# A change to a kernel

A Trainium2 kernel in raw Bass. Each change is traced through the code before it is run; then its result is given, and at the end why.

## The inputs

From the reference program:

~~~python
kernel_name = 'mk_xattn_ffn_d2_seqx_r8_659a2a'
~~~

The reference program's inputs, by name, type and shape:

~~~text
x: float32 [16, 56, 256]
ctx_2048: float32 [16, 1500, 256]
L0_xattn_Wq: float32 [256, 256]
L0_xattn_bq: float32 [256]
L0_xattn_Wkv: float32 [256, 512]
L0_xattn_bkv: float32 [512]
L0_xattn_Wp: float32 [256, 256]
L0_xattn_bp: float32 [256]
L0_ffn_gate_w: float32 [256, 32]
L0_ffn_wg: float32 [32, 256, 96]
L0_ffn_wu: float32 [32, 256, 96]
L0_ffn_wd: float32 [32, 96, 256]
L0_ffn_sg: float32 [256, 192]
L0_ffn_su: float32 [256, 192]
L0_ffn_sd: float32 [192, 256]
L1_xattn_decay: float32 []
L1_xattn_W_in: float32 [256, 256]
L1_xattn_b_in: float32 [256]
L1_xattn_W_out: float32 [256, 256]
L1_xattn_b_out: float32 [256]
L1_xattn_gamma: float32 [256]
L1_xattn_beta: float32 [256]
L1_ffn_router_w: float32 [8, 256]
L1_ffn_w1: float32 [8, 352, 256]
L1_ffn_w2: float32 [8, 256, 176]
~~~

## The kernel

This version passes the check below. Parts that the changes do not touch are left out, as marked.

~~~python
import math
from contextlib import ExitStack
import concourse.bass as bass
from concourse import mybir
BATCH, SEQ, DIM = 16, 56, 256
TOK = BATCH * SEQ
LCTX = 1500
NKEY = BATCH * LCTX
HEADS, HDIM = 16, 16
P = 128
NC = DIM // P
TT = 2 * SEQ
# ... lines 13 to 15 left out
KT = 125
GEN = 4
NGEN = NKEY // (KT * GEN)
# ... lines 19 to 23 left out
QB = P
NQB = TOK // QB
# ... lines 26 to 52 left out
QMAX = 127.0
EPS = 1e-5
LOG255 = math.log(255.0)
TINY = 1e-8
def build(nc, t):
# ... lines 58 to 62 left out
    def semaphore(name):
# ... lines 64 to 70 left out
    def two(name):
        return [semaphore(f"{name}{u}") for u in range(2)]
    def sbuf(st, name, shape, dt=f32):
        return st.enter_context(nc.sbuf_tensor(name, shape, dt))
    def psum(st, name, shape, dt=f32):
# ... lines 76 to 79 left out
    def dve_done(ins):
        ins.then_inc(dve_wrote, 1)
        dve.wait_ge(dve_wrote, 1).then_inc(dve_wrote, -1)
# ... lines 83 to 98 left out
    def bcast(vec, n):
        return vec.rearrange("(a n) -> a n", a=1).to_broadcast([n, vec.shape[0]])
    def halves_of(w):
        return w.rearrange("(c p) n -> p c n", p=P)
    ident = sbuf(ctx, "ident", [P, P])
    ident_b = sbuf(ctx, "ident_b", [P, P], bf16)
    resid = sbuf(ctx, "resid", [TT, NTT, DIM])
    v_scale = sbuf(ctx, "v_scale", [KT, DIM])
    summary = sbuf(ctx, "summary", [BATCH, DIM])
    v_inv = sbuf(ctx, "v_inv", [KT, DIM])
    v_amax = sbuf(ctx, "v_amax", [KT, DIM])
    av = sbuf(ctx, "av", [P, HALF])
    hT = sbuf(ctx, "hT", [P, NC, TOK])
    wp = sbuf(ctx, "wp", [P, NC, DIM])
    unit_max = sbuf(ctx, "unit_max", [QB, NQB, NCH * NPIECE])
# ... lines 114 to 127 left out
    sq = sbuf(key_st, "sq", [QB, NQB, HEADS])
    run_max = sbuf(key_st, "run_max", [QB, NQB])
    shift = sbuf(key_st, "shift", [QB, NQB])
    shift_parts = sbuf(key_st, "shift_parts", [QB, NQB, SROWS], bf16)
# ... lines 132 to 137 left out
    def constants():
        ident_ready, ident_b_ready = semaphore("ident_ready"), semaphore("ident_b_ready")
        def pool_program():
            pool_done(pool.memset(ident[:, :], 0.0))
            pool.affine_select(out=ident[:, :], in_=ident[:, :], compare_op=ALU.not_equal, fill=1.0, base=0,
                               pattern=[[-1, P]], channel_multiplier=1).then_inc(ident_ready, 1)
        def dve_program():
            dve.wait_ge(ident_ready, 1).then_inc(ident_ready, -1)
            dve.tensor_copy(ident_b[:, :], ident[:, :]).then_inc(ident_b_ready, 1)
# ... lines 147 to 155 left out
    class LayerNorm:
# ... lines 157 to 172 left out
        def normal(self, tiles):
            std = self.std[:, tiles[0]:tiles[-1] + 1]
            dve.wait_ge(self.std_ready, 1).then_inc(self.std_ready, -1)
            dve_done(dve.reciprocal(std, std))
            for i in tiles:
                last = dve.tensor_scalar(self.h[:, i, :], self.x[:, i, :], self.mv[:, i, 0:1], self.std[:, i:i + 1],
                                         ALU.subtract, ALU.mult)
# ... lines 180 to 188 left out
    def transpose_tokens(h, ps):
        for c in range(NC):
            for i in range(NTT):
                last = pe.transpose(ps[:, 2 * c + i // TPH, (i % TPH) * TT:(i % TPH + 1) * TT],
                                    h[:, i, c * P:(c + 1) * P], ident[0:TT, 0:TT])
        return last
    def copy_transposed(hT, ps):
        for c in range(NC):
            last = act.activation(hT[:, c, :].rearrange("p (b n) -> p b n", b=2), ps[:, 2 * c:2 * c + 2, 0:HALF], ACT.Copy)
# ... lines 198 to 239 left out
    def head_max(h1):
        dve_done(dve.tensor_reduce(run_max[:, :], unit_max[:, :, :], axis=AX.X, op=ALU.max))
        dve_done(dve.tensor_tensor(shift[:, :], run_max[:, :],
                                   sq[:, :, bass.ds(h1, 1)].rearrange("p b o -> p (b o)"), ALU.mult))
        dve_done(dve.tensor_scalar(shift[:, :], shift[:, :], -1.0, LOG255, ALU.mult, ALU.add))
# ... lines 245 to 252 left out
    def scaled_values(h, half):
# ... lines 254 to 256 left out
        pool_done(pool.tensor_tensor(part, part,
                                     v_inv[:, bass.ds(h * HDIM, HDIM)].rearrange("p (o d) -> p o d", o=1)
                                     .to_broadcast([KT, VTILES, HDIM]), ALU.mult))
# ... lines 260 to 265 left out
    def keys_and_values():
        st = ExitStack()
        home = e_home[:, :, :, :].rearrange("p s g n -> p (s g n)")
        cx = [home[:, u * NC * GK:(u + 1) * NC * GK].rearrange("p (c n) -> p c n", c=NC) for u in range(3)]
        lo = 3 * NC * GK
# ... lines 271 to 290 left out
        TB = HEADS * TBATCH // P
        PT = PARTS * HEADS * TBATCH
        t_home = sbuf(st, "t_home", [P, PT + PARTS * TB * KT], bf16)
        t_parts = [x.rearrange("p (r h t) -> p r h t", r=PARTS, h=HEADS) for x in (
            sbuf(st, "t_parts0", [KT, PT], bf16)[:, :], t_home[0:KT, 0:PT])]
        t_rows_sb = t_home[:, PT:].rearrange("p (r b k) -> p r b k", r=PARTS, k=KT)
        t_rest = sbuf(st, "t_rest", [KT, GEN, HEADS])
        GROUPS = NTT * HEADS
        q = t_home[0:TT, 0:2 * NTT * DIM].bitcast(f32)
        h = q.rearrange("p (t n) -> p t n", n=DIM)
        kh = k_home
        q_parts = kh[0:TT, 0:NTT * NROWS]
        lo = NTT * NROWS
        q_rows_sb = [kh[:, lo + u * TOK:lo + (u + 1) * TOK] for u in range(2)]
        lo += 2 * TOK
        wq = kh[:, lo:lo + 2 * NC * DIM].bitcast(f32).rearrange("p (c n) -> p c n", c=NC)
        lo += 2 * NC * DIM
        q_amax, q_sc = (kh[0:TT, lo + i * 2 * GROUPS:lo + (i + 1) * 2 * GROUPS].bitcast(f32) for i in range(2))
        q0_in = sbuf(st, "q0_in", [TT, NTT, PARTS, HDIM], bf16)
        norm = LayerNorm(st, resid, h, "q")
# ... lines 311 to 319 stand in the diff
        q0_turned = ps1[0].bitcast(bf16)[0:HROWS, 0:TOK]
        psp = ps_q[0:TT, :, :].rearrange("p b (i n) -> p (b i) n", n=DIM)
        wq_landed, h_ready, h_turned, hT_ready, q_ready, q_kept, sc_ready, sc_stored = (
            semaphore(n) for n in ("wq_landed", "hq_ready", "hq_turned", "hTq_ready", "q_ready", "q_kept",
                                   "q_sc_ready", "q_sc_stored"))
        q_stored = two("q_stored")
        ints_ready, qv_ready, qh_ready, qr_ready, qm_ready, ql_ready, q0_ready, q0_in_ready, q0_made = (
            semaphore(n) for n in ("q_ints_ready", "q_values_ready", "q_high_ready", "q_rest_ready", "q_mid_ready",
                                   "q_low_ready", "q0_ready", "q0_in_ready", "q0_made"))
        q_copied, qi_ready, qs_ready = (semaphore(n) for n in ("q_copied", "q_inverse_ready", "q_scaled_ready"))
        rows_kept, rows_used = semaphore("rows_kept"), semaphore("rows_used")
        chunk_stored, sq_landed, decay_landed = (semaphore(n) for n in ("chunk_stored", "sq_landed", "decay_landed"))
        v_amax_ready, v_turned, v_most_ready, v_all_ready, v_inv_ready, scales_ready, home_free = (
            semaphore(n) for n in ("v_amax_ready", "v_turned", "v_most_ready", "v_all_ready", "v_inv_ready",
                                   "scales_ready", "home_free"))
        s_full, s_free, t_copied, t_out = (semaphore(n) for n in ("s_full", "s_free", "t_copied", "t_out"))
        wkv_landed, bk_landed, bv_landed, bias_ready = (
            semaphore(n) for n in ("wkv_landed", "bk_landed", "bv_landed", "k_bias_ready"))
        cx_ld, cx_free = ([semaphore(f"{n}{u}") for u in range(3)] for n in ("cx_ld", "cx_free"))
        k_full, k_free, v_full, v_free = (semaphore(n) for n in ("k_full", "k_free", "v_full", "v_free"))
# ... lines 340 to 343 left out
        high_ready, rest_ready = semaphore("high_ready"), semaphore("rest_ready")
        mid_ready, low_ready = semaphore("mid_ready"), semaphore("low_ready")
        parts_free, rows_full, turn_free, rows_copied = (
            semaphore(n) for n in ("parts_free", "rows_full", "turn_free", "rows_copied"))
# ... lines 348 to 352 left out
        def per_group(x):
            return x.rearrange("p (g o) -> p g o", o=1).to_broadcast([TT, GROUPS, HDIM])
# ... lines 355 to 362 left out
        def per_head(x, count):
            return x.rearrange("p t (h o) -> p t h o", o=1).to_broadcast([KT, count, HEADS, HDIM])
# ... lines 365 to 367 left out
        def in_stage(n):
            return 0 <= n < NGEN
        def first_bank(n, b):
            if n < NGEN - 4:
                return ps1[(n * NQB + b) % 2]
            return (ps1[0], ps1[1], ps_k[0], ps_k[1])[((n - NGEN + 4) * NQB + b) % 4]
# ... lines 374 to 379 left out
        def sp_program():
# ... lines 381 to 391 left out
            for n in range(NGEN):
                sp.wait_ge(cx_free[n % 3], 1).then_inc(cx_free[n % 3], -1)
                if n + 3 < NGEN:
                    load_ctx(n + 3)
                if n % 2 == 1:
# ... lines 397 to 400 left out
                    if g == NGEN // 2 - 1:
# ... lines 402 to 413 left out
        def pe_program():
# ... lines 415 to 454 left out
            def pieces(n):
                def piece(b):
                    if not in_stage(n) or b >= NQB:
# ... lines 458 to 467 left out
            def project_queries():
                pe.wait_ge(wq_landed, 16).then_inc(wq_landed, -16)
                pe.wait_ge(hT_ready, 1).then_inc(hT_ready, -1)
                for i in range(NTT):
                    pe.matmul(psp[:, i, :], ones[:, 0:TT], bias[:, DIM:], start=True, stop=False)
                    for c in range(NC):
                        last = pe.matmul(psp[:, i, :], hT[:, c, i * TT:(i + 1) * TT], wq[:, c, :], start=False,
# ... lines 475 to 485 left out
                    pe.wait_ge(ql_ready, 1).then_inc(ql_ready, -1)
                ps = pst[turned.next()].rearrange("p b k -> p (b k)")
                pe.wait_ge(turn_free, 1).then_inc(turn_free, -1)
                for i in range(NTT):
                    last = pe.transpose(ps[:, i * TT:(i + 1) * TT], q_parts[:, i * NROWS + b * P:i * NROWS + (b + 1) * P],
                                        ident_b[0:TT, 0:TT])
                last.then_inc(rows_full, 1)
            pe.wait_ge(bias_ready, 1).then_inc(bias_ready, -1)
            pe.wait_ge(wkv_landed, 16).then_inc(wkv_landed, -16)
            def shift_rows():
                pe.wait_ge(shift_ready, 1).then_inc(shift_ready, -1)
                for i, lo in enumerate((0, 4)):
                    pe.wait_ge(s_free, 1).then_inc(s_free, -1)
                    for b in range(lo, min(lo + 4, NQB)):
                        last = pe.matmul(ps1[i][0:SROWS, (b - lo) * QB:(b - lo + 1) * QB], shift_parts[:, b, :],
                                         ident_b[:, :], start=True, stop=True, tile_position=(0, 0))
                    last.then_inc(shift_turned, 1)
            def turn_tops():
                pe.wait_ge(v_free, 2).then_inc(v_free, -2)
                pe.wait_ge(v_amax_ready, 1).then_inc(v_amax_ready, -1)
# ... lines 506 to 515 stand in the diff
                piece = pieces(n - 4)
                for p in range(2):
                    project(n, p, piece)
                    if n in QTURNS:
                        turn_queries(QTURNS.index(n) * 2 + p)
                    if scales_of(n, p) is not None:
                        turn_scales(*scales_of(n, p))
                    turn(n - 3, 2 * p, piece)
                    if (n, p) == (0, 1):
                        pe.wait_ge(h_ready, 1).then_inc(h_ready, -1)
                        transpose_tokens(h, ps_q).then_inc(h_turned, 1)
                    if (n, p) == (1, 0):
                        project_queries()
                    if (n, p) == (3, 0):
                        turn_first_queries()
            for n in range(NGEN - 3, NGEN):
                piece = pieces(n - 1)
                turn(n, 0, no_piece)
                for b in range(3):
                    piece(b)
                turn(n, 2, no_piece)
                for b in range(3, NQB):
                    piece(b)
# ... lines 539 to 545 stand in the diff
                piece(2 * r)
                piece(2 * r + 1)
                turn_scales(NBATCH - 1, r)
            piece(NQB - 1)
            shift_rows()
            pe.wait_ge(s_free, 4).then_inc(s_free, -4)
            pe.wait_ge(k_free, 2).then_inc(k_free, -2)
            pe.wait_ge(turn_free, 2).then_inc(turn_free, -2)
        def dve_program():
            def keys_of(m):
                return psk[m % 2][:, :, :].rearrange("p t (h d) -> p t h d", d=HDIM)
            def scale_wait():
                dve.wait_ge(scale_step, 1).then_inc(scale_step, -1)
            def quantised(m):
                n, p = divmod(m, 2)
                if p == 0:
                    dve.wait_ge(parts_free, 1).then_inc(parts_free, -1)
                made = dve.tensor_scalar(parts[n % 4][:, 2 * p:2 * p + 2, 0:DIM], scaled[m % 2][:, :, :], ROUND, ROUND,
                                         ALU.add, ALU.subtract)
                if p == 1:
                    made.then_inc(kr_ready, 1)
# ... lines 567 to 569 left out
            def maximum(n, b):
                if not in_stage(n):
                    return
                dve.wait_ge(s_full, 1).then_inc(s_full, -1)
                top = dve.tensor_reduce(unit_max[:, b, n:n + 1], first_bank(n, b)[:, 0:GK], axis=AX.X, op=ALU.max)
                if b < NQB - 1:
                    top.then_inc(s_free, 1)
                else:
                    dve_done(top)
                    dve.sem_inc(s_free, 1)
                    dve.sem_inc(rows_used, 1)
            def value_top(n, half):
                if half == 0:
                    dve.wait_ge(v_biased, 1).then_inc(v_biased, -1)
                lo, heads = n % 2 * GEN, slice(half * HEADS // 2, (half + 1) * HEADS // 2)
                vg = vb[n // 2 % 2][:, heads, lo:lo + GEN, :].rearrange("p h t d -> p h d t")
                top = v_tops[:, 1 + n % TOPS, half * P:(half + 1) * P].rearrange("p (h d) -> p h d", d=HDIM)
                dve.tensor_reduce(top, vg, axis=AX.X, op=ALU.max, apply_absolute_value=True).then_inc(top_done, 1)
            def value_seen(n, half):
                dve.wait_ge(top_done, 1).then_inc(top_done, -1)
                if n % TOPS == TOPS - 1:
                    cols = slice(half * P, (half + 1) * P)
                    lo, to = ((0, TOPS + 1), (1, 0))[n // TOPS % 2]
                    most = v_amax[:, cols] if n == NGEN - 1 else v_tops[:, to, cols]
                    tops = v_tops[:, lo:lo + TOPS + 1, cols]
                    dve_done(dve.tensor_reduce(most, tops.rearrange("p s c -> p c s"), axis=AX.X, op=ALU.max))
                if half == 1 and n % 2 == 1:
                    dve.sem_inc(v_seen, 1)
# ... lines 598 to 609 stand in the diff
                dve_done(dve.tensor_reduce(q_amax, q_groups(), axis=AX.X, op=ALU.max, apply_absolute_value=True))
                dve_done(dve.tensor_scalar(q_sc, q_amax, 1.0 / QMAX, TINY, ALU.mult, ALU.max))
                dve.sem_inc(sc_ready, 1)
                dve.reciprocal(q_amax, q_sc).then_inc(qi_ready, 1)
            def query_ints():
                dve.wait_ge(qs_ready, 1).then_inc(qs_ready, -1)
                dve_done(dve.tensor_scalar(q_part(0), q_groups(), ROUND, ROUND, ALU.add, ALU.subtract))
                dve.sem_inc(ints_ready, 2)
            dve.wait_ge(bk_landed, 32).then_inc(bk_landed, -32)
            dve_done(dve.tensor_copy(bias_part[0], bk))
            dve_done(dve.tensor_tensor(bias_rest, bk, bias_part[0], ALU.subtract))
            dve_done(dve.tensor_copy(bias_part[1], bias_rest))
            dve_done(dve.tensor_tensor(bias_part[2], bias_rest, bias_part[1], ALU.subtract))
            dve_done(dve.tensor_scalar(bias[:, :], bias_part[0], ident[0:PARTS, 0:1], None, ALU.mult))
            dve_done(dve.scalar_tensor_tensor(bias[:, :], bias_part[1], ident[0:PARTS, 1:2], bias[:, :],
                                              ALU.mult, ALU.add))
            dve_done(dve.memset(ones[:, :], 1.0))
            dve.scalar_tensor_tensor(bias[:, :], bias_part[2], ident[0:PARTS, 2:3], bias[:, :],
                                     ALU.mult, ALU.add).then_inc(bias_ready, 1)
            dve_done(dve.memset(v_tops[:, 0, :], 0.0))
# ... lines 630 to 633 left out
                dve.sem_inc(k1_free[u], 1)
                dve.sem_inc(k2_free[u], 1)
                dve.sem_inc(q1_free[u], 1)
                dve.sem_inc(q2_free[u], 1)
            dve.sem_inc(vr_free, 1)
            for m in range(2 * NGEN):
                n, p = divmod(m, 2)
                if m == 4:
                    query_scales()
                if m == 6:
                    query_ints()
                if m == 8:
                    dve.wait_ge(q0_made, 1).then_inc(q0_made, -1)
                    dve_done(dve.tensor_copy(q0[:, :], q0_turned))
                    dve.sem_inc(s_free, 1)
                    dve.sem_inc(q0_ready, 1)
                maximum(n - 4, 4 * p)
                if m > 0:
                    scaled_keys(m - 1)
                maximum(n - 4, 4 * p + 1)
# ... lines 654 to 679 stand in the diff
                if n == NGEN - 4:
                    for half in range(2):
                        value_top(NGEN - 1, half)
                        value_seen(NGEN - 1, half)
# ... lines 684 to 691 stand in the diff
            other_parts()
            for i, (lo, hi) in enumerate(((0, BANK), (BANK, TOK))):
                dve.wait_ge(shift_turned, 1).then_inc(shift_turned, -1)
                dve_done(dve.tensor_copy(q2[0][0:SROWS, lo:hi], ps1[i][0:SROWS, 0:hi - lo]))
                dve.sem_inc(s_free, 1)
            dve.sem_inc(q2_ready, 1)
            dve.wait_ge(parts_free, 4).then_inc(parts_free, -4)
        def pool_program():
            def scale_parts(n):
                batch, lo = divmod(n * GEN, TBATCH)
                high, mid, low = (t_parts[batch % 2][:, i, :, lo:lo + GEN].rearrange("p h t -> p t h")
                                  for i in range(PARTS))
                inv = k_inv[:, n * GEN:(n + 1) * GEN, :]
                pool_done(pool.tensor_copy(high, inv))
                pool_done(pool.tensor_tensor(t_rest[:, :, :], inv, high, ALU.subtract))
                pool_done(pool.tensor_copy(mid, t_rest[:, :, :]))
                pool_done(pool.tensor_tensor(low, t_rest[:, :, :], mid, ALU.subtract))
            def add_bias(n):
                pool.wait_ge(v_kept, 1).then_inc(v_kept, -1)
                lo = n % 2 * GEN
                x = vb[n // 2 % 2][:, :, lo:lo + GEN, :]
                added = pool.tensor_tensor(
                    x, x, bv[:, :].rearrange("p (h o d) -> p h o d", h=HEADS, o=1).to_broadcast([KT, HEADS, GEN, HDIM]),
                    ALU.add)
                if n % 2 == 0:
                    added.then_inc(v_biased, 1)
                else:
                    pool_done(added)
                    pool.sem_inc(v_biased, 1)
                    pool.sem_inc(v_ready, 1)
            def low_part(n):
                pool.wait_ge(mid_ready, 1).then_inc(mid_ready, -1)
                pool.tensor_tensor(part(2, n), by_head(rest[n % 2]), part(1, n), ALU.subtract).then_inc(low_ready, 1)
# ... lines 725 to 728 left out
            for n in range(NGEN):
                q4, r4 = by_head(kq[n % 2]), by_head(rest[n % 2])
                if n in (2, 3):
# ... lines 732 to 734 left out
                    made = pool.tensor_tensor(q_groups()[:, half, :], q_part(0)[:, half, :], per_group(q_sc)[:, half, :],
                                              ALU.mult)
                    if n == 3:
                        made.then_inc(qv_ready, 1)
                if n in (5, 6):
                    half = slice((n - 5) * GROUPS // 2, (n - 4) * GROUPS // 2)
                    if n == 5:
                        pool.wait_ge(qh_ready, 1).then_inc(qh_ready, -1)
                    made = pool.tensor_tensor(q_groups()[:, half, :], q_groups()[:, half, :], q_part(1)[:, half, :],
                                              ALU.subtract)
                    if n == 6:
                        made.then_inc(qr_ready, 1)
                if n in (8, 9):
                    half = slice((n - 8) * GROUPS // 2, (n - 7) * GROUPS // 2)
                    if n == 8:
                        pool.wait_ge(qm_ready, 1).then_inc(qm_ready, -1)
                    made = pool.tensor_tensor(q_part(3)[:, half, :], q_groups()[:, half, :], q_part(2)[:, half, :],
                                              ALU.subtract)
                    if n == 9:
                        made.then_inc(ql_ready, 1)
                if n == STORED - 4:
# ... lines 756 to 762 stand in the diff
                pool.wait_ge(kr_ready, 1).then_inc(kr_ready, -1)
                pool.tensor_tensor(q4, ints(n), per_head(tiles_of(k_scale, n, 0, GEN), GEN), ALU.mult)\
                    .then_inc(kq_ready, 1)
                if n > 0:
# ... lines 767 to 784 stand in the diff
                whole_values(vt0, half)
        def act_program():
            def keep_values(n, p):
                g = n // 2
                if n % 2 == 0 and p == 0 and g >= 2:
                    act.wait_ge(v_seen, 1).then_inc(v_seen, -1)
                    act.wait_ge(v_out[g % 2], 16).then_inc(v_out[g % 2], -16)
                act.wait_ge(v_full, 1).then_inc(v_full, -1)
                lo = n % 2 * GEN + 2 * p
                act.activation(vb[g % 2][:, :, lo:lo + 2, :],
                               psv[p][:, :, :].rearrange("p t (h d) -> p h t d", d=HDIM), ACT.Copy).then_inc(v_copied, 1)
            def values_kept(n, p):
                act.wait_ge(v_copied, 1).then_inc(v_copied, -1)
                act.sem_inc(v_free, 1)
                if p == 1:
                    act.sem_inc(v_kept, 1)
                    act.sem_inc(cx_free[n % 3], 1)
            def copy_rows(n, i):
                u = n % 2
                if i == 0 and n >= 2:
                    act.wait_ge(rows_out[u], 16).then_inc(rows_out[u], -16)
                    act.wait_ge(rows_used, 1).then_inc(rows_used, -1)
                act.wait_ge(rows_full, 1).then_inc(rows_full, -1)
                copied = act.activation(rows[u][:, :, i * KT:(i + 1) * KT], pst[copied_turns.next()][:, :, 0:KT], ACT.Copy)
# ... lines 809 to 816 left out
            def copy_scales(batch, r):
# ... lines 818 to 820 left out
                act.activation(t_rows_sb[:, r, :, :], pst[copied_turns.next()][:, 0:TB, 0:KT], ACT.Copy)\
# ... lines 822 to 827 left out
            def high_part(n):
                act.wait_ge(kq_ready, 1).then_inc(kq_ready, -1)
                act.activation(part(0, n), by_head(kq[n % 2]), ACT.Copy).then_inc(high_ready, 1)
            def mid_part(n):
                act.wait_ge(rest_ready, 1).then_inc(rest_ready, -1)
                act.activation(part(1, n), by_head(rest[n % 2]), ACT.Copy).then_inc(mid_ready, 1)
            v_copied = semaphore("v_copied")
            copied_turns = Count()
            def keep_queries():
                act.wait_ge(q_ready, 1).then_inc(q_ready, -1)
                for b in range(4):
                    kept = act.activation(h[:, 2 * b:2 * b + 2, :], psp[:, 2 * b:2 * b + 2, :], ACT.Copy,
# ... lines 840 to 844 left out
            def copy_queries(b):
# ... lines 846 to 849 left out
                act.activation(q_rows_sb[u], pst[copied_turns.next()].rearrange("p b k -> p (b k)")[:, 0:TOK], ACT.Copy)\
# ... lines 851 to 862 left out
            for n in range(NGEN + 4):
                if n == 3:
                    act.wait_ge(ints_ready, 1).then_inc(ints_ready, -1)
                    first = q_parts.rearrange("p (t x) -> p t x", t=NTT)[:, :, 0:HDIM]
                    for r in range(PARTS):
                        last = act.activation(q0_in[:, :, r, :], first, ACT.Copy)
                    last.then_inc(q0_in_ready, 1)
                if n == 5:
                    act.wait_ge(qv_ready, 1).then_inc(qv_ready, -1)
                    act.activation(q_part(1), q_groups(), ACT.Copy).then_inc(qh_ready, 1)
                if n == 8:
                    act.wait_ge(qr_ready, 1).then_inc(qr_ready, -1)
                    act.activation(q_part(2), q_groups(), ACT.Copy).then_inc(qm_ready, 1)
                if in_stage(n - 2) and n - 2 < NGEN - 1:
# ... lines 877 to 884 left out
                if in_stage(n):
                    values_kept(n, 0)
                if in_stage(n - 1):
                    high_part(n - 1)
                if n - 2 == NGEN - 1:
                    mid_part(n - 2)
                if n == 1:
                    keep_queries()
                if in_stage(n):
                    keep_values(n, 1)
                copy_others(n, 1)
                for i in range(2, 4) if in_stage(n - 3) else ():
                    copy_rows(n - 3, i)
                if n == 0:
                    act.wait_ge(h_turned, 1).then_inc(h_turned, -1)
                    copy_transposed(hT, ps_q).then_inc(hT_ready, 1)
                if n == QTURNS[-1] + 2:
                    for u in range(2):
                        act.wait_ge(q_stored[u], 16).then_inc(q_stored[u], -16)
                if in_stage(n):
# ... lines 905 to 910 stand in the diff
            act.activation(decay[:, :], decay[:, :], ACT.Sigmoid)
            act.activation(warm[:, :], ident[0:1, 0:1], ACT.Exp)
            act.wait_ge(t_out, 16 * SROWS).then_inc(t_out, -16 * SROWS)
            act.wait_ge(rows_used, 2).then_inc(rows_used, -2)
            act.wait_ge(v_seen, 2).then_inc(v_seen, -2)
            for u in range(2):
                act.wait_ge(rows_out[u], 16).then_inc(rows_out[u], -16)
        sp_program()
        pe_program()
        dve_program()
        pool_program()
        act_program()
        st.close()
    stage(keys_and_values)
    psA = psum(ctx, "ps_sweep1", [P, 4, BANK])
    LAST = (HEADS - 1) % (P // HDIM) * HDIM
    SPREAD = {(NCH - 2, 4): (0, 0), (NCH - 2, 12): (0, 1), (NCH - 1, 4): (1, 0), (NCH - 1, 12): (1, 1)}
    LAG = 5
    QUART = HALF // 2
    UNITS = NQB * NPIECE
# ... lines 931 to 937 left out
    def attention():
        st = ExitStack()
# ... lines 940 to 976 left out
        z_landed, raw_landed, raw_free, wp_landed, wp_last_landed, bp_landed = (
            semaphore(n) for n in ("z_landed", "raw_landed", "raw_free", "wp_landed", "wp_last_landed", "bp_landed"))
        z_ready, z_spread, scales_turned, wp_ready, wp_scaled, heads_ready = (
            semaphore(n) for n in ("z_ready", "z_spread", "scales_turned", "wp_ready", "wp_scaled", "heads_ready"))
        fold_ready, z_folded, av_folded, last_ready = (
            semaphore(n) for n in ("fold_ready", "z_folded", "av_folded", "last_ready"))
        e_ready, e_free, r_ready, e_odd, r_odd = (
            semaphore(n) for n in ("e_ready", "e_free", "r_ready", "e_odd", "r_odd"))
        ones_ready = semaphore("ones_ready")
        sums_done, av_ready, av_kept, av_stored = (
            semaphore(n) for n in ("sums_done", "av_ready", "av_kept", "av_stored"))
        bias_landed, w_landed = semaphore("bias_landed"), semaphore("w_landed")
        b_in_ready, x_sum_ready, mean_ready, proj_ready, summary_ready = (
            semaphore(n) for n in ("b_in_ready", "x_sum_ready", "mean_ready", "proj_ready", "summary_ready"))
# ... lines 991 to 1097 left out
        def pe_program():
# ... lines 1099 to 1123 left out
            def piece(n, y):
                j, at, b = n // UNITS, n % UNITS // NQB, n % NQB
# ... lines 1126 to 1135 left out
            def sums(i, u, part, head_end=False, shared=False):
# ... lines 1137 to 1161 left out
                elif part == 1:
# ... lines 1163 to 1170 left out
            def shift_rows(places):
                pe.wait_ge(shift_ready, 1).then_inc(shift_ready, -1)
                for lo in (0, 4):
                    ps = turn.next()
                    pe.wait_ge(s1_free, 1).then_inc(s1_free, -1)
                    for at in places:
                        for b in range(lo, min(lo + 4, NQB)):
# ... lines 1178 to 1187 left out
            def turn_scales():
                ps = turn.next()
                pe.wait_ge(s1_free, 1).then_inc(s1_free, -1)
                for c in range(NC):
                    last = pe.matmul(ps[:, c:c + 1], v_scale[0:1, c * P:(c + 1) * P], one[:, :], start=True, stop=True)
# ... lines 1193 to 1201 left out
            def project(tiles):
                for i in tiles:
# ... lines 1204 to 1206 left out
                    for c in range(NC):
                        rows = P if c == 0 else LAST
                        pe.matmul(psp[:, i, :], hT[0:rows, c, i * TT:(i + 1) * TT], wp[0:rows, c, :],
# ... lines 1210 to 1228 left out
            def head(h1, h2, finished, y, more):
                first, second = h1 is not None, h2 is not None
                def step_sums(i, u, head_start):
# ... lines 1232 to 1240 left out
                    elif not head_start or finished is not None:
                        sums(at + CT, 1 - u, 1 - i % 2, head_end=head_start and i == LAG - 1,
                             shared=not first and not head_start)
                def chunk(j, u, head_start, last):
# ... lines 1245 to 1267 left out
                    for i in range(CT) if first else ():
# ... lines 1269 to 1271 left out
                        for g in range(2):
                            if second:
# ... lines 1274 to 1276 left out
                                elif not head_start:
                                    exponentials(w + CT, 1 - g, 1 - u, 1 - y, False)
                                elif finished is not None:
# ... lines 1280 to 1327 left out
        def act_program():
# ... lines 1329 to 1340 left out
            def copy_sums():
                act.wait_ge(sums_done, 1).then_inc(sums_done, -1)
                act.wait_ge(av_stored, 128).then_inc(av_stored, -128)
                act.activation(av[:, :], psav[:, 0:HALF], ACT.Copy).then_inc(av_ready, 1)
# ... lines 1345 to 1357 left out
        def dve_program():
            turn = Turn()
            def piece(n, y):
                j, at, b = n // UNITS, n % UNITS // NQB, n % NQB
# ... lines 1362 to 1395 left out
            def weights():
                dve_done(dve.memset(ones_c[:, :], 1.0))
                dve_done(dve.tensor_scalar(keep[:, :], ones_c[:, :], decay[:, 0:1], None, ALU.mult))
                dve_done(dve.tensor_tensor_scan(weight[:, :], keep[:, :], ones_c[:, :], 0.0, ALU.mult, ALU.add))
                dve_done(dve.tensor_reduce(wsum[:, :], weight[:, :], axis=AX.X, op=ALU.add))
                dve_done(dve.tensor_copy(keep[:, :], weight[:, ::-1]))
            def rounded(i):
                dve.wait_ge(e_odd, 1).then_inc(e_odd, -1)
                dve.tensor_scalar(r[i % SLOTS][:, :, :], e[i % SLOTS][0:KT, :, :], 1.0, HALFWORD, ALU.mult, ALU.add)\
                   .then_inc(r_odd, 1)
            def weigh_context(b, c):
# ... lines 1407 to 1409 left out
                dve_done(dve.tensor_tensor_reduce(out=prod[:, :], in0=cb[u][:, c, :], in1=keep[:, :], scale=1.0,
                                                  scalar=0.0, op0=ALU.mult, op1=ALU.add,
# ... lines 1412 to 1418 left out
            def invert_part(i):
                part = z[:, i // 2, i % 2 * QUART:(i % 2 + 1) * QUART]
                dve_done(dve.reciprocal(part, part))
                if i == 3:
                    dve.sem_inc(z_ready, 1)
            def scale_projection():
# ... lines 1425 to 1427 left out
                for c in range(NC):
                    last = dve.tensor_tensor(wp[:, c, :], wp[:, c, :], ps[:, c:c + 1].to_broadcast([P, DIM]), ALU.mult)
# ... lines 1430 to 1437 left out
            def normalise(c, g):
# ... lines 1439 to 1441 left out
                dve_done(dve.tensor_tensor(hT[0:rows, c, g * HALF:(g + 1) * HALF], raw[0:rows, g, :], ps[0:rows, 0:HALF],
                                           ALU.mult))
# ... lines 1444 to 1446 left out
            def add_bias():
                dve.wait_ge(bp_landed, 16).then_inc(bp_landed, -16)
                dve_done(dve.tensor_tensor(resid[:, :, :], resid[:, :, :], bp[:, :].rearrange("p (o d) -> p o d", o=1)
                                           .to_broadcast([TT, NTT, DIM]), ALU.add))
            def kept_sums(j, i):
# ... lines 1452 to 1463 left out
                if (j, i) == (NCH - 1, CT - 8):
                    dve.wait_ge(bias_landed, 32).then_inc(bias_landed, -32)
                    dve.tensor_scalar(b_in[:, :], b_in[:, :], wsum[:, 0:1], None, ALU.mult).then_inc(b_in_ready, 1)
                if (j, i) == (NCH - 1, CT - 6):
                    add_bias()
            def last_head():
                dve.wait_ge(z_folded, 1).then_inc(z_folded, -1)
                dve_done(dve.reciprocal(attn_last[:, :], ps2[0][0:QUAD + HDIM, 0:HALF]))
                dve.wait_ge(av_folded, 1).then_inc(av_folded, -1)
                dve.tensor_tensor(attn_last[:, :], attn_last[:, :], ps2[1][0:QUAD + HDIM, 0:HALF], ALU.mult)\
# ... lines 1474 to 1513 left out
            for g in range(2):
                lo = g * QUAD
                dve.tensor_tensor(fold[:, g, :], ident[:, lo:lo + HDIM], ident[:, lo + 2 * QUAD:lo + 2 * QUAD + HDIM], ALU.add)
                lo += HDIM
                last = dve.tensor_tensor(fold_z[:, g, :], ident[:, lo:lo + 1].to_broadcast([P, HDIM]),
                                         ident[:, lo + 2 * QUAD:lo + 2 * QUAD + 1].to_broadcast([P, HDIM]), ALU.add)
# ... lines 1520 to 1522 left out
            for m in range(NC):
                last = dve.tensor_scalar(mean[:, m, :], ps1[0][:, m * BATCH:(m + 1) * BATCH], b_in[:, m:m + 1], 1.0 / LCTX,
                                         ALU.add, ALU.mult)
# ... lines 1526 to 1529 left out
        def pool_program():
            def rounded(i):
                pool.wait_ge(e_ready, 1).then_inc(e_ready, -1)
                pool.tensor_scalar(r[i % SLOTS][:, :, :], e[i % SLOTS][0:KT, :, :], 1.0, HALFWORD, ALU.mult, ALU.add)\
# ... lines 1534 to 1571 left out
    def turn_half(h, hT, ps, g):
        for c in range(NC):
            for i in range(TPH):
                last = pe.transpose(ps[:, 2 * g + c, i * TT:(i + 1) * TT], h[:, g * TPH + i, c * P:(c + 1) * P],
                                    ident[0:TT, 0:TT])
        return last
    def copy_half(hT, ps, g):
        for c in range(NC):
            last = act.activation(hT[:, c, g * HALF:(g + 1) * HALF], ps[:, 2 * g + c, 0:HALF], ACT.Copy)
        return last
    def project_half(hT, w, ps, g, width):
        to = routes(ps, g, width)
        for i in range(TPH):
            for c in range(NC):
                lo = g * HALF + i * TT
                last = pe.matmul(to[:, i, :], hT[:, c, lo:lo + TT], w[:, c, 0:width], start=(c == 0), stop=(c == NC - 1))
# ... lines 1588 to 1590 left out
    class Experts:
        def __init__(self, st, tag, n_exp, f, ffn):
# ... lines 1593 to 1599 left out
            (self.sel_ready, self.parts_ready, self.comb_turned, self.comb_ready, self.gate_full, self.w_full,
             self.up_full, self.gate_ready, self.w_read, self.hid_ready, self.dn_done) = (
                semaphore(n + tag) for n in ("sel_ready", "cparts_ready", "comb_turned", "comb_ready", "gate_full",
# ... lines 1603 to 1633 left out
        def copy_weights(self, g):
            act.wait_ge(self.comb_turned, 1).then_inc(self.comb_turned, -1)
            act.activation(self.combT[:, g * HALF:(g + 1) * HALF], self.ffn.ps_turn[0:self.rows, 0:HALF], ACT.Copy)\
               .then_inc(self.comb_ready, 1)
        def on_pe(self, hT, beside, used=None):
            ffn = self.ffn
            def inner(ps, x, n, g, lo):
                for c in range(NC):
                    at = c * 2 * P + lo
                    last = pe.matmul(ps[0:n, 0:HALF], ffn.gu_w[:, x, at:at + n], hT[:, c, g * HALF:(g + 1) * HALF],
# ... lines 1644 to 1692 left out
        def on_dve(self, beside):
            ffn, count = self.ffn, len(self.tiles)
            for h, x, n, g in self.steps():
                dve.wait_ge(self.gate_ready, 1).then_inc(self.gate_ready, -1)
                dve.wait_ge(self.w_full, 1).then_inc(self.w_full, -1)
                dve_done(dve.tensor_tensor(ffn.weighted[h % 2][0:n, :], ffn.ps_w[0:n, 0:HALF], ffn.gate[0:n, :], ALU.mult))
# ... lines 1699 to 1702 left out
                dve.tensor_tensor(ffn.hid[h % 2][0:n, :], ffn.ps_up[0:n, 0:HALF], ffn.weighted[h % 2][0:n, :], ALU.mult)\
# ... lines 1704 to 1739 left out
    def over_tokens(v, width):
        return v[:, :].rearrange("p (o d) -> p o d", o=1).to_broadcast([TT, TPH, width])
    def per_token(v, width):
        return v.rearrange("p (t o) -> p t o", o=1).to_broadcast([TT, TPH, width])
    class FirstBlock:
        def __init__(self, st, h, hT, ps, psb, experts):
            self.h, self.hT, self.ps, self.experts = h, hT, ps, experts
# ... lines 1747 to 1756 left out
        def on_pe(self, part, g):
            if part == 2:
                pe.wait_ge(self.h_ready, 1).then_inc(self.h_ready, -1)
                turn_half(self.h, self.hT, self.ps, g).then_inc(self.h_turned, 1)
            if part == 3:
# ... lines 1762 to 1764 left out
                project_half(self.hT, self.gw, self.ps, g, N_EXP0).then_inc(self.gated, 1)
            if part == 5:
                self.experts.turn_weights(g)
        def on_act(self, part, g):
            if part == 1:
                self.norm.on_act(range(g * TPH, (g + 1) * TPH))
            if part == 3:
                act.wait_ge(self.h_turned, 1).then_inc(self.h_turned, -1)
                copy_half(self.hT, self.ps, g).then_inc(self.hT_ready, 1)
# ... lines 1774 to 1781 left out
        def on_dve(self, part, g):
# ... lines 1783 to 1791 left out
            if part == 4:
                dve.wait_ge(self.score_ready, 1).then_inc(self.score_ready, -1)
                self.choose(self.score, self.mask, g)
                dve_done(dve.tensor_tensor(mask, mask, score[:, :, PAD0:], ALU.mult))
                dve_done(dve.tensor_reduce(total, mask, axis=AX.X, op=ALU.add))
            if part == 5:
                dve_done(dve.tensor_scalar(total, total, 1e-20, None, ALU.add))
                dve_done(dve.reciprocal(total, total))
                dve_done(dve.tensor_tensor(comb[:, :, 0:N_EXP0], mask, per_token(total, N_EXP0), ALU.mult))
# ... lines 1801 to 1804 left out
    class SecondBlock:
        def __init__(self, st, h, hT, ps, experts):
            self.h, self.hT, self.ps, self.experts = h, hT, ps, experts
# ... lines 1808 to 1820 left out
            (self.rw_landed, self.gb_landed, self.sel_ready, self.resid_ready, self.summed, self.h_ready, self.h_turned,
             self.hT_ready, self.routed, self.diff_ready, self.exp_ready) = (
                semaphore(n) for n in ("rw_landed", "gb_landed", "sel_ready", "resid_ready", "summed", "h1_ready",
                                       "h1_turned", "hT1_ready", "routed", "diff_ready", "exp_ready"))
        def on_pe(self, part, g):
# ... lines 1826 to 1833 left out
            if part == 7:
                pe.wait_ge(self.h_ready, 1).then_inc(self.h_ready, -1)
                turn_half(self.h, self.hT, self.ps, g).then_inc(self.h_turned, 1)
            if part == 8:
# ... lines 1838 to 1840 left out
                project_half(self.hT, self.rw, self.ps, g, N_EXP1).then_inc(self.routed, 1)
            if part == 10:
                self.experts.turn_weights(g)
        def on_act(self, part, g):
# ... lines 1845 to 1851 left out
            if part == 8:
                act.wait_ge(self.h_turned, 1).then_inc(self.h_turned, -1)
                copy_half(self.hT, self.ps, g).then_inc(self.hT_ready, 1)
# ... lines 1855 to 1860 left out
        def on_dve(self, part, g):
# ... lines 1862 to 1875 left out
            if part == 4:
# ... lines 1877 to 1879 left out
                dve_done(dve.tensor_tensor(h, h, over_tokens(self.gamma, DIM), ALU.mult))
# ... lines 1881 to 1890 left out
            if part == 9:
# ... lines 1892 to 1894 left out
                dve.tensor_tensor(diff, logit[:, :, PAD1:], self.top[:, of, PAD1:PAD1 + 1]
                                  .to_broadcast([TT, TPH, N_EXP1]), ALU.subtract).then_inc(self.diff_ready, 1)
            if part == 10:
                dve.wait_ge(self.exp_ready, 1).then_inc(self.exp_ready, -1)
                dve_done(dve.tensor_tensor(diff, diff, mask, ALU.mult))
                dve_done(dve.tensor_reduce(total, diff, axis=AX.X, op=ALU.add))
                dve_done(dve.reciprocal(total, total))
                dve_done(dve.tensor_tensor(self.experts.comb[:, of, :], diff, per_token(total, N_EXP1), ALU.mult))
                self.experts.split_weights(g)
    def epilogue():
        st = ExitStack()
# ... lines 1906 to 1911 left out
        one, two_ = FirstBlock(st, h, hT, ps, psb, first), SecondBlock(st, h, hT, ps, second)
# ... lines 1913 to 1936 left out
        def pe_program():
# ... lines 1938 to 1948 left out
            first.on_pe(hT, beside_first, tiles_used)
            second.on_pe(hT, beside_second)
# ... lines 1951 to 2034 left out
~~~

## The check

Each version is built for the chip and then run in the instruction-level simulator with its race detector on. The run must end, and the outputs must be finite and agree with the reference within bounds. A version can fail by a data race, a semaphore race, a deadlock, NaN or inf, wrong values, a read of memory that it has not written, or a refusal by the build. The simulator fills memory that was never written with NaN and refuses most reads of bytes that still belong to an earlier tile.

## Change 1, to the kernel above

~~~diff
--- before.py
+++ after.py
@@ -311,9 +311,9 @@
         ps_k = [psum(st, f"ps_k{i}", [P, BANK]) for i in range(2)]
         ps_v = [psum(st, f"ps_v{i}", [P, BANK]) for i in range(2)]
         psk, psv = ([x[0:KT, :].rearrange("p (t n) -> p t n", n=DIM) for x in banks] for banks in (ps_k, ps_v))
-        tops_turned, turned_tops = ps_v[0][:, 0:NC * KT].rearrange("p (c k) -> p c k", k=KT), ps_v[1][0:KT, 0:DIM]
+        tops_turned, spread_ways = ps_v[0][:, 0:NC * KT].rearrange("p (c k) -> p c k", k=KT), ps_v[1][0:KT, 0:2 * DIM]
         v_most = sbuf(st, "v_most", [P, NC])
-        v_wide = hT[:, :, 0:KT]
+        v_ways = sbuf(st, "v_ways", [P, 2, NC])
         ps_q = psum(st, "ps_q", [P, 4, BANK])
         pst = [ps_q[:, i, :].bitcast(bf16).rearrange("p (b k) -> p b k", k=P) for i in range(2)]
         ps1 = [ps_q[:, 2 + i, :] for i in range(2)]
@@ -506,10 +506,13 @@
                 for c in range(NC):
                     last = pe.transpose(tops_turned[:, c, :], v_amax[:, c * P:(c + 1) * P], ident[0:KT, 0:KT])
                 last.then_inc(v_turned, 1)
-            def spread_tops():
+            def spread_scales():
                 pe.wait_ge(v_most_ready, 1).then_inc(v_most_ready, -1)
-                for c in range(NC):
-                    last = pe.matmul(turned_tops[:, c * P:(c + 1) * P], v_wide[:, c, :], ident[:, :], start=True, stop=True)
+                for k in range(2):
+                    for c in range(NC):
+                        lo = k * DIM + c * P
+                        last = pe.matmul(spread_ways[:, lo:lo + P], v_ways[:, k, c:c + 1].to_broadcast([P, KT]),
+                                         ident[:, :], start=True, stop=True)
                 last.then_inc(v_all_ready, 1)
             no_piece = pieces(-1)
             for n in range(NGEN):
@@ -539,7 +542,7 @@
                 if n == NGEN - 2:
                     turn_tops()
                 if n == NGEN - 1:
-                    spread_tops()
+                    spread_scales()
             pe.wait_ge(scales_ready, 1).then_inc(scales_ready, -1)
             piece = pieces(NGEN - 1)
             for r in range(PARTS):
@@ -598,12 +601,8 @@
             def largest_values():
                 dve.wait_ge(v_turned, 1).then_inc(v_turned, -1)
                 dve_done(dve.tensor_reduce(v_most[:, :], tops_turned, axis=AX.X, op=ALU.max))
-                dve.tensor_copy(v_wide, v_most[:, :].rearrange("p (c o) -> p c o", o=1).to_broadcast([P, NC, KT]))\
-                   .then_inc(v_most_ready, 1)
-            def value_scales():
-                dve.wait_ge(v_all_ready, 1).then_inc(v_all_ready, -1)
-                dve_done(dve.tensor_scalar(v_scale[:, :], turned_tops, 1.0 / QMAX, TINY, ALU.mult, ALU.max))
-                dve.reciprocal(v_inv[:, :], v_scale[:, :]).then_inc(v_inv_ready, 1)
+                dve_done(dve.tensor_scalar(v_ways[:, 0, :], v_most[:, :], 1.0 / QMAX, TINY, ALU.mult, ALU.max))
+                dve.reciprocal(v_ways[:, 1, :], v_ways[:, 0, :]).then_inc(v_most_ready, 1)
             def query_scales():
                 dve.wait_ge(q_kept, 1).then_inc(q_kept, -1)
                 dve.sem_inc(s_free, 2)
@@ -654,26 +653,30 @@
                 dve.wait_ge(k_full, 1).then_inc(k_full, -1)
                 dve.tensor_reduce(amax[m % 2][:, :, :], keys_of(m), axis=AX.X, op=ALU.max, apply_absolute_value=True)\
                    .then_inc(scale_step, 1)
-                if n > 0:
+                if 0 < n and m < 2 * NGEN - 1:
                     value_top(n - 1, p)
                 scale = tiles_of(k_scale, n, 2 * p, 2)
                 scale_wait()
                 dve.tensor_scalar(scale, amax[m % 2][:, :, :], 1.0 / QMAX, TINY, ALU.mult, ALU.max).then_inc(scale_step, 1)
                 if m > 0:
                     quantised(m - 1)
-                maximum(n - 4, 4 * p + 2)
+                if m < 2 * NGEN - 1:
+                    maximum(n - 4, 4 * p + 2)
                 inv = k_inv[:, n * GEN + 2 * p:n * GEN + 2 * p + 2, :]
                 scale_wait()
                 dve.reciprocal(inv, scale).then_inc(scale_step, 1)
-                if n > 0:
+                if 0 < n and m < 2 * NGEN - 1:
                     value_seen(n - 1, p)
                 scale_wait()
                 dve.tensor_tensor(by_head(scaled[m % 2]), keys_of(m), per_head(inv, 2), ALU.mult).then_inc(x_done, 1)
                 if p == 0:
                     maximum(n - 4, 3)
+            maximum(NGEN - 5, NQB - 1)
             scaled_keys(2 * NGEN - 1)
             dve.sem_inc(s_free, 2)
             quantised(2 * NGEN - 1)
+            value_top(NGEN - 2, 1)
+            value_seen(NGEN - 2, 1)
             for n in range(NGEN - 4, NGEN):
                 for b in range(NQB):
                     maximum(n, b)
@@ -684,8 +687,6 @@
                     dve.sem_inc(v_amax_ready, 1)
                 elif n == NGEN - 3:
                     largest_values()
-                elif n == NGEN - 2:
-                    value_scales()
             dve.wait_ge(sq_landed, 16).then_inc(sq_landed, -16)
             head_max(0)
             high_part()
@@ -756,7 +757,8 @@
                     for u in range(2):
                         pool_done(pool.memset(k2[u][:, CK:], 0.0))
                         pool_done(pool.memset(k1[u][ROWS1:, CK:], 0.0))
-                add_bias(n)
+                if n < NGEN - 1:
+                    add_bias(n)
                 if n == 1:
                     pool.wait_ge(qi_ready, 1).then_inc(qi_ready, -1)
                     pool.tensor_tensor(q_groups(), q_groups(), per_group(q_amax), ALU.mult).then_inc(qs_ready, 1)
@@ -767,18 +769,22 @@
                     low_part(n - 1)
                 pool.wait_ge(high_ready, 1).then_inc(high_ready, -1)
                 left = pool.tensor_tensor(r4, q4, part(0, n), ALU.subtract)
-                if n < NGEN - 1:
+                if n < NGEN - 2:
                     left.then_inc(rest_ready, 1)
                     scale_parts(n)
+                elif n == NGEN - 2:
+                    left.then_inc(rest_ready, 1)
+                    add_bias(NGEN - 1)
                 else:
                     pool_done(left)
                     pool.sem_inc(rest_ready, 1)
+            scale_parts(NGEN - 2)
+            low_part(NGEN - 1)
+            scale_parts(NGEN - 1)
+            pool.sem_inc(scales_ready, 1)
             pool.wait_ge(home_free, 1).then_inc(home_free, -1)
             for i in range(SLOTS):
                 pool_done(pool.memset(e_home[3 * QUAD:, i, :, :], OFFSET))
-            low_part(NGEN - 1)
-            scale_parts(NGEN - 1)
-            pool.sem_inc(scales_ready, 1)
             pool.wait_ge(v_inv_ready, 1).then_inc(v_inv_ready, -1)
             for half in range(2):
                 scaled_values(0, half)
@@ -905,6 +911,9 @@
                     values_kept(n, 1)
                 if n == STORED:
                     act.sem_inc(chunk_stored, 1)
+            act.wait_ge(v_all_ready, 1).then_inc(v_all_ready, -1)
+            act.activation(v_inv[:, :], spread_ways[:, DIM:], ACT.Copy).then_inc(v_inv_ready, 1)
+            act.activation(v_scale[:, :], spread_ways[:, 0:DIM], ACT.Copy)
             for r in range(PARTS):
                 copy_scales(NBATCH - 1, r)
             act.wait_ge(decay_landed, 16).then_inc(decay_landed, -16)
~~~

### Trace

1. The hunks, in order.
 - Allocation: `turned_tops` becomes `spread_ways = ps_v[1][0:KT, 0:2 * DIM]`. `v_wide` in `hT` goes. `v_ways` [P, 2, NC], 16 bytes a partition, is new.
 - PE: `spread_tops` (2 matmuls) becomes `spread_scales` (4 matmuls). The call site is renamed.
 - DVE: `largest_values` computes scale and inverse into `v_ways`. `value_scales` and its call go.
 - DVE loop: at m = 95, `value_top`, `value_seen` and one `maximum` move after the loop.
 - Pool: `add_bias(47)` moves to the end of trip 46, and `scale_parts(46)` to after the loop. The tail now raises `scales_ready` before `home_free` is awaited.
 - ACT: after its loop it waits on `v_all_ready` and copies `v_inv` and `v_scale` out of PSUM.

2. Constants: NKEY = 24000 and KT*GEN = 500, so NGEN = 48. TOK = 896, so NQB = 7. NC = 2. The last DVE trip is m = 95, with n = 47 and p = 1.

3. Is `spread_ways` in bounds? 2 * DIM = 512 fp32 is 2 KiB, exactly the bank `ps_v[1]`. Each matmul writes columns lo..lo+127 with lo = 0, 128, 256, 384 on 125 partitions. All four use `start=True`, which clears written-bits across the bank. The Trainium skill's PSUM page says the bits are cleared and not the data, and no group accumulates afterwards, so earlier columns survive.

4. Is the stationary operand legal and right? `v_ways[:, k, c:c+1].to_broadcast([P, KT])` is [128, 125] with step 0 along the free dimension, while partitions still come from dim 0. The moving operand is `ident`, [128, 128]. Output [j, x] = sum over p of v_ways[p,k,c] * ident[p,x] = v_ways[x,k,c], for every row j. That is channel c*128+x, the layout `v_scale` and `v_inv` had. Off-diagonal products are zero times finite values: TINY = 1e-8 bounds the inverse at about 1e8. Shapes and values agree.

5. Who writes `v_ways` before PE reads it? `dve_done(dve.tensor_scalar(v_ways[:, 0, :], ...))` writes k = 0 and waits. `dve.reciprocal(v_ways[:, 1, :], v_ways[:, 0, :]).then_inc(v_most_ready, 1)` writes k = 1. PE opens with `pe.wait_ge(v_most_ready, 1)`. All four columns are written, and the same-engine read has its wait. Scale-then-invert is the removed arithmetic, done per channel before the spread.

6. Is `ps_v[1]` free when PE writes it? `turn_tops` runs earlier on PE and does `pe.wait_ge(v_free, 2)`, which covers both value banks. `first_bank` for n >= 44 uses `ps1` and `ps_k` only, so later pieces stay off `ps_v`. DVE reads `ps_v[0]` before raising `v_most_ready`. ACT reads `ps_v[1]` after `v_all_ready`, raised by the fourth matmul, and the TensorE page says matmuls complete in program order. No bank is shared in time.

7. Do the semaphores pair? `v_all_ready`: PE adds one and ACT now takes it; the DVE taker is gone with `value_scales`. `v_inv_ready`: ACT adds one, and the printed Pool wait takes it. `v_most_ready` keeps its pair.

8. The `v_scale` copy carries no increment; who orders its reader? The printed readers are in `attention`, such as PE's `v_scale[0:1, ...]`. The body of `stage` is left out. The neighbouring `act.activation(decay[:, :], decay[:, :], ACT.Sigmoid)` has no increment either, and `attention` reads `decay` on DVE in `weights`, whose printed lines show no wait. That suggests an ordering at the stage boundary but does not show it. ACT's queue is strict FIFO by the skill, and copies that increment may follow in `copy_scales`. This stays a small residue.

9. Can ACT's new wait deadlock? `spread_scales` needs `v_most_ready`, which needs DVE to finish `maximum(45, ·)` and `v_turned`. PE issues pieces 45 and `turn_tops` in its tail trip n = 46, and `spread_scales` at the end of tail trip n = 47. `turn_tops` needs `v_amax_ready`, raised after `maximum(44, ·)`, whose pieces PE issues in tail trip n = 45. ACT has left its loop by the new wait, so it has done `copy_rows(47)` (trip 50) and `mid_part(47)` (trip 49). PE wants nothing later from ACT before `spread_scales`: `turn_scales` for the last batch and pieces 47 come after it. The chain has no cycle.

10. DVE at m = 95: the guard skips `value_top(46, 1)`, `maximum(43, 6)` and `value_seen(46, 1)`. After the loop come `maximum(NGEN - 5, NQB - 1)` = `maximum(43, 6)`, then `scaled_keys(95)`, then `s_free` +2, `quantised(95)`, `value_top(46, 1)` and `value_seen(46, 1)`. Each call occurs once. Does `s_free` change order? The +1 for the `ps1` bank still precedes the +2 for `ps_k`. Between the old and new places of the maximum are only `scale_wait`s fed by DVE itself, so piece (43, 6) gains no new dependence. `scale_step` alternates as before.

11. Is the value maximum complete? `value_top(46, 0)` runs at m = 94 and half 1 now after the loop. Both precede `value_top(47, ·)` and the final reduce into `v_amax`, which runs at n = 44 of the tail. `value_seen(46, 1)` would raise `v_seen` only for odd n, so that count is untouched. `top_done` is consumed directly after each top.

12. Pool trip 46: `left`, `rest_ready`, then `add_bias(47)`. Formerly the same `left`, then `scale_parts(46)`, then `add_bias(47)` at the start of trip 47. The move jumps only over `scale_parts(46)`, which has no cross-engine wait. Can ACT reach `values_kept(47, 1)` while Pool waits for `v_kept`? ACT trip 47 needs `high_part(46)`, fed by `kq_ready` of trip 46, already issued. `turn(44)` needs `low_part(44)`, done in Pool trip 45. It can.

13. Could `v_biased` for 47 meet the wait meant for 46? `value_top(46, 0)` takes its count at m = 94 before `quantised(93)` raises `kr_ready` for 46. Pool needs that `kr_ready`, then `high_ready`, before `left` and `add_bias(47)`. The increments stay separated.

14. Pool tail: `scale_parts(46)`, `low_part(47)`, `scale_parts(47)`, `scales_ready`. `low_part(47)` waits on `mid_ready`, raised in ACT trip 49 from `rest_ready` of 47, which the `else` branch still raises. Scales of 46 lie in the last batch: TB >= 1 makes TBATCH at least 8 tiles, so 46 and 47 share it. PE reads that batch only after `scales_ready`, and both calls end in `pool_done`. The `e_home` memset stays behind `home_free`; formerly `low_part(47)` ran after it, so its operands were not there. The old order made `scales_ready` wait for `home_free`; dropping that removes an edge only.

15. Weighing. Nothing found fails. The riskiest new access is ACT's read of `spread_ways` into `v_inv` and `v_scale`, closed by `act.wait_ge(v_all_ready, 1)` and, toward Pool, by `v_inv_ready`. Residues are the unsignalled `v_scale` write across the unseen stage boundary and 16 more bytes of SBUF. The forecast is a pass.

Verdict before the run: it passes the check (chance of passing: 87 in 100).

### Result

The version passed the check. It also gave the right result on a Trainium2 chip.

## Why change 1 passed

A near version read memory that it had not written, or went out of bounds:

~~~text
RuntimeError: Attempt to read data for sbuf tensor vb1 (id: 35) accessed memory that's uninitialized
~~~

From that version to this one:

~~~diff
--- before.py
+++ after.py
@@ -654,5 +654,5 @@
                 dve.tensor_reduce(amax[m % 2][:, :, :], keys_of(m), axis=AX.X, op=ALU.max, apply_absolute_value=True)\
                    .then_inc(scale_step, 1)
-                if 0 < m < 2 * NGEN - 1:
+                if 0 < n and m < 2 * NGEN - 1:
                     value_top(n - 1, p)
                 scale = tiles_of(k_scale, n, 2 * p, 2)
@@ -666,5 +666,5 @@
                 scale_wait()
                 dve.reciprocal(inv, scale).then_inc(scale_step, 1)
-                if 0 < m < 2 * NGEN - 1:
+                if 0 < n and m < 2 * NGEN - 1:
                     value_seen(n - 1, p)
                 scale_wait()
~~~

The easiest break lies in the DVE loop's guards. `value_top(n - 1, p)` and `value_seen(n - 1, p)` handle the generation before n, so trips m = 0 and m = 1, both with n = 0, must skip them. `if 0 < n and m < 2 * NGEN - 1:` does that. It also drops the pair at m = 95, which the calls after the loop make good.

The near version tested `0 < m`. At m = 1, n = 0 and p = 1, so it called `value_top(-1, 1)`. Half 1 skips the `v_biased` wait. In Python `-1 // 2 % 2` is 1 and `-1 % 2 * GEN` is 4, so `vb[n // 2 % 2]` selects the second value buffer, tiles 4 to 7. ACT's `keep_values` first writes that buffer at n = 2. The message names `vb1` as uninitialized, which fits this read.

Not run beyond the message: `value_seen(-1, 1)` would also have met `n % TOPS == TOPS - 1` and added an extra `v_seen`.

The rule that decides the case, no read of unwritten memory, comes from the check and the message; the index arithmetic comes from the code. This version passed in the simulator and on the chip.

The trace in hindsight. The forecast was right. No step's conclusion is false. One sentence of step 11 is false as worded: `top_done` is consumed directly after the top only in the calls after the loop. Inside the loop other DVE work stands between `value_top` and `value_seen`, though each count is still taken before the next top, so nothing rests on it. Step 10 comes nearest to the decisive guard: it accounts for the skipped m = 95 calls and their single replacements, but never runs m = 0 or m = 1, so the lower bound `0 < n` that the near version lacked goes untested. Step 11 shows that the two halves for 46 precede the final reduce. Steps 8, 12 and 14 lean on left-out lines: the body of `stage`, the value of STORED and the value of TBATCH. The pass in the simulator and the right result on the chip show no failure there, but do not show which unseen line orders step 8's copy.

To carry over. When a guard on a software-pipelined loop is edited to cut the last trip, run the first trips as well: a call on `n - 1` with n = 0 gives a negative index, which Python's floor division and modulo quietly turn into a real buffer that nothing has written.
